# A change to a kernel

A Trainium2 kernel in raw Bass. Each change is traced through the code before it is run; then its result is given, and at the end why.

## The inputs

From the reference program:

~~~python
kernel_name = 'mk_decoder_postln_d2_seqx_r4_bc47c2'
~~~

The reference program's inputs, by name, type and shape:

~~~text
x: float32 [8, 100, 256]
ctx_1024: float32 [8, 361, 256]
mask_Bx1xSxS2_ik1: int32 [8, 1, 100, 361]
L0_attn_Wa_w: float32 [64, 256]
L0_attn_Wa_b: float32 [64]
L0_attn_B_w: float32 [64, 256]
L0_attn_C_w: float32 [256, 64]
L0_attn_D_w: float32 [256, 256]
L0_xattn_Wq: float32 [256, 256]
L0_xattn_bq: float32 [256]
L0_xattn_Wk: float32 [256, 256]
L0_xattn_bk: float32 [256]
L0_xattn_Wv: float32 [256, 256]
L0_xattn_bv: float32 [256]
L0_xattn_Wo: float32 [256, 256]
L0_xattn_bo: float32 [256]
L0_ffn_gate_w: float32 [8, 256]
L0_ffn_expert_w: float32 [8, 256, 256]
L0_ffn_expert_b: float32 [8, 256]
L0_ffn_combine_w: float32 [256, 256]
L1_attn_norm_w: float32 [4, 256]
L1_attn_W_in: float32 [4, 1024, 256]
L1_attn_conv_w: float32 [4, 512, 4]
L1_attn_conv_b: float32 [4, 512]
L1_attn_W_x: float32 [4, 96, 512]
L1_attn_W_dt: float32 [4, 512, 64]
L1_attn_b_dt: float32 [4, 512]
L1_attn_A_log: float32 [4, 512, 16]
L1_attn_D: float32 [4, 512]
L1_attn_W_out: float32 [4, 256, 512]
L1_xattn_Wq: float32 [256, 256]
L1_xattn_bq: float32 [256]
L1_xattn_Wk: float32 [256, 256]
L1_xattn_bk: float32 [256]
L1_xattn_Wv: float32 [256, 256]
L1_xattn_bv: float32 [256]
L1_xattn_Wo: float32 [256, 256]
L1_xattn_bo: float32 [256]
L1_ffn_clip_x: float32 [1]
L1_ffn_clip_down: float32 [1]
L1_ffn_w_gate: float32 [704, 256]
L1_ffn_w_up: float32 [704, 256]
L1_ffn_w_down: float32 [256, 704]
~~~

## The kernel

This version passes the check below. Parts that the changes do not touch are left out, as marked.

~~~python
from contextlib import ExitStack
import concourse.bass as bass
from concourse import mybir
ALU = mybir.AluOpType
ACT = mybir.ActivationFunctionType
F32 = mybir.dt.float32
BF16 = mybir.dt.bfloat16
I32 = mybir.dt.int32
AX = mybir.AxisListType
RMAX = bass.bass_isa.ReduceOp.max
B, S, D = 8, 100, 256
SK = 361
# ... lines 13 to 20 left out
NL = 4
DI = 512
CD = DI // P
RK, NS, DC = 64, 16, 4
G = 2
GB = B // G
GT = GB * S
I = 704
IC = 8
# ... lines 30 to 36 left out
SET_EXP_LN = 6
SET_EXP_TANH = 0
SET_SILU = 18
SET_SOFTPLUS = 24
SEGMENT = 4
NQ = NS // SEGMENT
# ... lines 43 to 46 left out
UNITS = NQ * CD
LAG_R = 2
BX, HS = 3, 4
# ... lines 50 to 52 left out
AT = {
# ... lines 54 to 66 left out
    "G": 11,
# ... lines 68 to 79 left out
    "1XT": 9,
    "1Q": 14,
    "1R": 3,
    "1S": 0,
    "1C": 4,
    "1O": (8, 5),
    "1N": (9, 6),
# ... lines 87 to 120 stand in the diff
    "vX": 6,
    "gX": 7,
    "pK": (7, 8),
    "aK": (8, 9),
    "pV": (9, 10, 11),
    "vV": (10, 11, 12),
    "pXT": 12,
# ... lines 128 to 131 left out
AHEAD = {
    "aQ": 97,
    "gN": 99,
    "aH": 100,
    "pT": 101,
    "aT": 101,
    "pX": (105, 106, 107, 108, 135, 135, 142, 146),
    "aC": (111, 111, 112, 112),
    "vC": (112, 113),
    "aS": 115,
    "pB": 119,
    "pD": (121, 122, 123, 124),
    "aD": 134,
# ... lines 145 to 149 left out
def wait(eng, sem, value):
    if isinstance(value, int) and value <= 0:
        return
    eng.wait_ge(sem, value)
# ... lines 154 to 161 left out
class Region:
    def __init__(self, tensor, at=0):
        self.t, self.at = tensor, at
    def take(self, *shape, dtype=F32):
# ... lines 166 to 169 left out
        a = self.t[:, self.at:self.at + words]
        self.at += words
# ... lines 172 to 180 left out
class AttnRows:
# ... lines 182 to 186 left out
    def take_scores(self, region):
        self.es = region.take(2 * QUAD, SKP)
        self.aT = region.take(2, QUAD * KC * S)
# ... lines 190 to 199 left out
def decoder(nc, inp, out):
    ctx = ExitStack()
    with ctx:
# ... lines 203 to 207 left out
        psf = ps[:, :, :].rearrange("p k n -> p (k n)")
# ... lines 209 to 251 left out
        bbc, cbc = mam.take(NQ, SEGMENT * GT), mam.take(NQ, SEGMENT * GT)
        delta, xc, sz = [None, None], [None, None], [None, None]
        delta[1] = mam.take(CD, GT)
        taps = mam.take(3, DC, P)
        mam.at += CD * GT - 3 * DC * P
        dx = mam.take(CD, GT)
        bx = mam.take(BX, SEGMENT * GT)
        hs = mam.take(HS, SEGMENT * GT)
        y2_at = mam.at
        y2 = mam.take(CD, GT)
        xc[1], sz[1] = (mam.take(CD, GT) for _ in range(2))
        assert front.at <= mam.at
        idle_start = mam.at
        idle = Region(arena, idle_start)
        delta[0], xc[0], sz[0] = (mam.take(CD, GT) for _ in range(3))
        htok = mam.take(GB, D)
        hT = mam.take(KD, GT)
        tail = Region(arena, max(mam.at, front.at))
        dbc = tail.take(GT)
        w_in = tail.take(KD, 2 * DI)
        w_x = tail.take(CD, RK + 2 * NS)
        w_dt = tail.take(DI)
        idle_end = tail.at
        w_out = tail.take(CD, D)
        small = tail.take(KD + CD * DC + 2 * CD + CD * NS)
        nw, cvw, cvb = small[:, 0:KD], small[:, KD:KD + CD * DC], small[:, 18:22]
        bdt, alog = small[:, 22:26], small[:, 26:]
        aneg = tail.take(2, CD * NS)
        dsk = tail.take(2, CD)
        dgd = tail.take(CD, P)
        assert tail.at <= WORDS, tail.at
# ... lines 283 to 288 left out
        ffn = Region(arena, back.at)
# ... lines 290 to 305 left out
        assert idle.at <= idle_end, (idle.at, idle_end)
        assert ffn.at <= idle_start, (ffn.at, idle_start)
        bc_dram = nc.dram_tensor("bc_scratch", (G, 2, NS, GT), F32)
# ... lines 309 to 329 left out
        def pre(g, at):
            k, r = divmod(g - at, H)
            return (k + 1,) if r == 0 and 0 <= k + 1 < B else ()
        def fin(g, at):
            k, r = divmod(g - at, H)
# ... lines 335 to 338 left out
        def keys_at(g, layer):
            for c in range(KD):
                if layer == 0:
                    for b in pre(g, AT["K"][c]):
                        yield b, c
                    continue
# ... lines 345 to 347 left out
        def values_at(g, layer):
            for kc in range(KC):
                if layer == 1:
                    for b in pre(g, AT["1V"][kc]):
                        yield b, kc
                    continue
# ... lines 354 to 365 left out
        class Attn:
            def __init__(self, layer, rows):
# ... lines 368 to 375 left out
                self.aT = rows.aT
# ... lines 377 to 403 left out
            def order(self):
# ... lines 405 to 428 left out
                for g in self.steps:
                    n, i = divmod(g - QUAD, QUAD)
# ... lines 431 to 438 left out
                    if g == AHEAD["pT"]:
                        yield from ((0, "mT0"), (0, "mT1"))
                    for e in range(2 * CD):
                        if g == AHEAD["pX"][e]:
# ... lines 443 to 457 left out
            def bank(self, b, name):
                if (b, name) not in self.place:
                    return p_bank(ROUNDS - 1, "a" + name)
# ... lines 461 to 465 left out
            def wait_full(self, eng, b, name):
                if (b, name) not in self.place:
                    p_full(eng, ROUNDS - 1, "a" + name)
                else:
                    eng.wait_ge(self.prod_full, self.place[b, name] + 1)
            def wait_free(self, eng, b, name):
# ... lines 472 to 475 left out
                if self.layer == 1 and k in (1, 2):
                    out_read_wait(eng, ROUNDS - 1)
                wait(eng, self.prod_free[k % 3], k // 3)
# ... lines 479 to 532 left out
        def norm_root(pool, par, many=1, table=stat):
            G_ = nc.gpsimd
            st = table[0:S, par:par + many]
# ... lines 536 to 561 left out
        def table(act, which):
            act.add_instruction(mybir.InstLoadActFuncSet(
                name=nc.get_next_instruction_name(), act_func_set_id=which, engine=mybir.EngineType.Activation))
# ... lines 565 to 594 left out
        def head_of(qd, i):
            c, e = divmod(qd, 2)
            return 8 * c + 2 * i + e
        def pe_scores(pe, a, n):
            if a.layer == 0 and n == 0:
                pe.wait_ge(xt_ready, B)
            b, qd = divmod(n, QUADS)
# ... lines 602 to 605 left out
            if a.layer == 1 and n == 0:
                pe.wait_ge(m_scan, 2 * UNITS * ROUNDS)
                wait_c(pe, UNITS * ROUNDS - 1)
            wait(pe, a.exp_ready if a.layer == 0 else a.max_ready, n * QUAD)
# ... lines 610 to 613 left out
        def pe_probs(pe, a, n, r):
            b, qd = divmod(n, QUADS)
            name = f"T{qd}{r}"
            a.wait_free(pe, b, name)
            for k in range(QUAD):
                i, kc = divmod(r * QUAD + k, KC)
# ... lines 620 to 627 left out
        def pe_values(pe, a, n):
            b, qd = divmod(n, QUADS)
            for r in range(KC):
                a.wait_read(pe, b, f"T{qd}{r}")
            if qd == 0:
                a.wait_read(pe, b, "V2")
                wait(pe, a.cT_ready, b)
            share = a.share
            for kc in range(KC):
                for i in range(QUAD):
                    last = mm(ps[32 * i:32 * i + 32, 4, qd // share * S:(qd // share + 1) * S],
                              a.vv[:, b % 2, kc * H + head_of(qd, i), :],
                              a.aT[:, n % 2, (i * KC + kc) * S:(i * KC + kc + 1) * S],
# ... lines 641 to 691 left out
        def pe_attn(pe, a, steps):
            for g in steps:
                n, i = divmod(g, QUAD)
# ... lines 695 to 705 left out
                if a.layer == 0:
                    for b in pre(g, AT["Q"]):
                        pe_q(pe, a, b, b % 2)
                    if g == AHEAD["pT"]:
                        pm_turn(pe, 0)
                    for e in range(2 * CD):
                        if g == AHEAD["pX"][e]:
# ... lines 713 to 735 left out
        def pe_attn_last(pe, a):
            for n in LAST_QUADS:
                if has_quad(n):
                    pe_scores(pe, a, n)
                if n < 2:
                    pm_out(pe, ROUNDS - 1, n)
# ... lines 742 to 774 left out
        def pe_xt(pe, b):
# ... lines 776 to 778 left out
            elif b == 0:
                pe.wait_ge(h_ready, G)
# ... lines 781 to 785 left out
        def act_k(act, a, b, par, c):
            n = f"K{c}"
            a.wait_full(act, b, n)
            if c == 0:
                wait(act, a.s_full, (b - 1) * QUADS)
            nc.scalar.activation(a.kT[:, par, c], ps[:, a.bank(b, n), 0:SK], ACT.Identity,
                                 bias=bk[:, c:c + 1], scale=1.0).then_inc(a.freed(b, n), 1)
        def act_exp(act, a, v):
            n, i = divmod(v, QUAD)
            act.wait_ge(a.max_ready, 2 * n + i // 2 + 1)
            nc.scalar.activation(a.es[0:S, v % 8, 0:SK], ps[0:S, i, 0:SK], ACT.Exp,
                                 bias=hstat[0:S, n % 2, 0, i:i + 1], scale=1.0,
                                 accum_out=hstat[0:S, n % 2, 1, i:i + 1]).then_inc(a.exp_ready, 1)
        def sum_at(n, i):
            c, e = divmod(n % QUADS, 2)
            k = 8 * c + 2 * i + 1 - e
            return slice(k, k + 1)
        def act_exp_last(act, a, v):
            n, i = divmod(v, QUAD)
            act.wait_ge(a.max_ready, v + 1)
            e = a.es[0:S, v % 8, 0:SK]
            nc.scalar.activation(e, e, ACT.Exp, bias=hstat[0:S, n % 2, 0, i:i + 1], scale=-1.0,
                                 accum_out=rsum[0:S, n // QUADS % 2, sum_at(n, i)]).then_inc(a.exp_ready, 1)
        def act_probs(act, a, n, r):
            b, qd = divmod(n, QUADS)
            name = f"T{qd}{r}"
            a.wait_full(act, b, name)
            wait(act, a.av_full, n - 1)
            nc.scalar.activation(a.aT[:, n % 2, r * QUAD * S:(r + 1) * QUAD * S], ps[:, a.bank(b, name), 0:QUAD * S],
                                 ACT.Copy).then_inc(a.freed(b, name), 1)
        def act_turn(act, a, b, name, dst, scale=1.0):
            a.wait_full(act, b, name)
            nc.scalar.activation(dst, ps[:, a.bank(b, name), 0:KD * S], ACT.Copy, scale=scale).then_inc(a.freed(b, name), 1)
        def act_attn(act, a, steps):
            for g in steps:
                n, i = divmod(g, QUAD)
# ... lines 822 to 831 left out
                if a.layer == 0:
                    if g == AHEAD["aQ"]:
                        am_square_first(act)
                        am_rates(act, 0)
                    if g == AHEAD["aH"]:
                        am_scale(act, 0, 0)
                    if g == AHEAD["aT"]:
                        am_turned(act, 0)
                    for c in range(CD):
                        if g == AHEAD["pX"][CD + c]:
                            am_z(act, 0, 0, c)
                        if g == AHEAD["pX"][c]:
                            am_raw(act, c)
                        if g == AHEAD["aC"][c]:
                            am_tap(act, c)
                    if g == AHEAD["aS"]:
                        table(act, SET_SILU)
                        am_silu(act, 0, 0)
                        table(act, SET_EXP_TANH)
                    if g == AHEAD["pB"]:
                        am_dbc(act, 0)
# ... lines 853 to 855 left out
                    if g == AHEAD["aD"]:
                        table(act, SET_SOFTPLUS)
                        am_soft_first(act)
                        table(act, SET_EXP_TANH)
                    for b in fin(g, AT["XT"]):
                        act_turn(act, a, b, "XT", a.x2T[:, b % 2])
                    for b in fin(g, AT["LG"]):
                        st = stat[0:S, b % 2]
                        act.wait_ge(a.lg_ready, b + 1)
                        nc.scalar.activation(probs[0:S, b % 2], ps[0:S, a.bank(b, "LG"), 0:E], ACT.Exp,
                                             bias=st[:, 12:13], scale=1.0,
                                             accum_out=st[:, 13:14]).then_inc(a.freed(b, "LG"), 1)
                    for j in range(E // 2):
                        for b in fin(g, AT["E"][j]):
                            a.wait_full(act, b, f"E{j}")
                            wait(act, a.so_free, b * 4 + j - 1)
# ... lines 872 to 878 stand in the diff
            for n in LAST_QUADS:
                for g in quad_steps(n)[:3]:
                    if has_head(g):
                        act_exp_last(act, a, g)
                        if n == B * QUADS - 1:
                            act_probs(act, a, n - 1, g % QUAD)
                if n == B * QUADS:
                    for r in range(KC):
                        act_probs(act, a, n - 1, r)
                for g in quad_steps(n):
                    for h in range(2):
                        if g == AT["1k"][h]:
                            am_keep(act, ROUNDS - 1, 1, h)
# ... lines 892 to 904 left out
                if n == 2 * QUADS:
                    act.wait_ge(ld_ffn, 16 * 4)
                    nc.scalar.activation(clip[:, :], clip[:, :], ACT.Exp, scale=-1.0).then_inc(f_sig, 1)
# ... lines 908 to 923 left out
        def pool_attn(pool, a):
            for g in a.steps:
                n, i = divmod(g, QUAD)
                if a.layer == 0:
# ... lines 928 to 930 left out
                    for at in ("N1", "N2"):
                        for b in fin(g, AT[at]):
# ... lines 933 to 946 left out
                else:
# ... lines 948 to 956 left out
                    if g in PIECES_AT:
                        quantise_piece(pool, PIECES_AT.index(g))
# ... lines 959 to 982 left out
        def dve_v(dve, a, b, par, kc):
# ... lines 984 to 986 left out
            if kc == 0:
                wait(dve, a.av_full, (b - 1) * QUADS)
# ... lines 989 to 1038 left out
        def dve_quad(dve, a, g):
            n, i = divmod(g, QUAD)
# ... lines 1041 to 1068 left out
        def dve_mix(dve, a, b, par, j):
# ... lines 1070 to 1074 left out
            for e in (2 * j, 2 * j + 1):
                src = so[0:S, j % 2, (e % 2) * D:(e % 2 + 1) * D]
                if e == 0:
                    step(nc.vector.tensor_scalar(m, src, pr[:, 0:1], None, ALU.mult))
                    continue
# ... lines 1080 to 1085 left out
        def dve_resid(dve, a, b):
# ... lines 1087 to 1092 left out
            if a.layer == 1:
                dve.wait_ge(a.in_ready, min(b + 3, B))
                wait(dve, a.x_ready, b - 1)
            norm_start(b % 2, z)
        def query_rows(dve, a, b):
            t = a.x1[0:S, b % 2]
            p_read(dve, ROUNDS - G + b // GB, f"O{b % GB // 2}")
# ... lines 1100 to 1103 left out
            wait(dve, a.in_ready, b - 1)
            wait(dve, a.x_ready, b - 3)
            norm_start(b % 2, t)
        def dve_attn(dve, a, steps):
            V = nc.vector
            for g in steps:
# ... lines 1110 to 1122 left out
                if a.layer == 0:
                    for b in pre(g, AT["Qc"]):
                        dve_q(dve, a, b, b % 2)
                    for k in range(2):
                        if g == AHEAD["vC"][k]:
# ... lines 1128 to 1138 left out
                    for b in fin(g, AT["G"]):
# ... lines 1140 to 1150 left out
                    if g == AHEAD["vU"][0]:
                        vm_first(dve)
                        vm_half(dve, 0, 0)
                    if g == AHEAD["vU"][1]:
                        vm_half(dve, 0, 1)
# ... lines 1156 to 1197 left out
        m_exp, m_bx, m_scan, m_cmd, m_cmp, m_red = (sem(n) for n in (
            "m_exp", "m_bx", "m_scan", "m_cmd", "m_cmp", "m_red"))
        m_skip, m_y2, m_zero = sem("m_skip"), sem("m_y2"), sem("m_zero")
        m_root, m_conv, m_soft = sem("m_root"), sem("m_conv"), sem("m_soft")
        m_taps = sem("m_taps")
        m_yt, m_yb = sem("m_yt"), sem("m_yb")
        ROUNDS = G * NL
# ... lines 1205 to 1207 left out
        for r in range(ROUNDS):
            if r:
                ORDER += [(r - 1, "O0"), (r - 1, "O1")]
            if r + 1 < ROUNDS:
                ORDER += [(r + 1, n) for n in PREP]
        ORDER += [(ROUNDS - 1, "a" + n) for n in ("K0", "K1", "V0", "V1", "V2", "XT", "Q0", "Q1")]
        ORDER += [(ROUNDS - 1, "O0"), (ROUNDS - 1, "O1")]
# ... lines 1215 to 1224 left out
        def p_free(eng, m, n):
            if first(m, n):
                attn[0].wait_free(eng, 0, "m" + n)
            else:
                wait(eng, m_free[place[m, n] % 2], place[m, n] // 2)
# ... lines 1230 to 1241 left out
        def turned_rows(c):
            at = y2_at + min((c + 1) * GT, CD * GT - GB * P)
            return arena[:, at:at + GB * P]
        def on_dve(u):
            return u % UNITS in DVE_C
        def dve_halves(unit, half):
            full, u = divmod(unit, UNITS)
            n = full * len(DVE_C) + sum(1 for k in DVE_C if k < u)
            return 2 * n + (half + 1 if on_dve(u) else 0)
        def pool_units(unit):
            return unit + 1 - dve_halves(unit, 1) // 2
        def wait_c(eng, unit):
            if on_dve(unit):
                eng.wait_ge(m_cmd, dve_halves(unit, 1))
            else:
                eng.wait_ge(m_cmp, pool_units(unit))
        def half_at(k):
            return (k % 2) * 1024
# ... lines 1260 to 1267 left out
        def sp_rows_out(sp, m, g):
            p_read(sp, m, "DB")
            sp.dma_start(bc_dram[g].rearrange("a r t -> (a r) t"), dbc[RK:RK + 2 * NS, :]).then_inc(m_bcout, 16)
            sp.wait_ge(m_bcout, 16 * m + 16)
        def row_source(g, which, nq):
            src = bc_dram[g, which, nq * SEGMENT:(nq + 1) * SEGMENT, :].rearrange("(o r) t -> o (r t)", o=1)
            return src.to_broadcast([P, SEGMENT * GT])
        def sp_b_rows(sp, m, g, nq):
            if m:
                sp.wait_ge(m_bx, UNITS * m - NQ + nq + 1)
            sp.dma_start(bbc[:, nq], row_source(g, 0, nq)).then_inc(m_bin[nq], 16)
        def sp_c_rows(sp, m, g, nq):
            if m:
                wait_c(sp, UNITS * m - NQ + nq)
            sp.dma_start(cbc[:, nq], row_source(g, 1, nq)).then_inc(m_cin[nq], 16)
        def sp_rows_in(sp, m, g):
            sp_b_rows(sp, m, g, 0)
            for nq in range(1, NQ):
                sp_b_rows(sp, m, g, nq)
                sp_c_rows(sp, m, g, nq - 1)
            sp_c_rows(sp, m, g, NQ - 1)
        def wait_c_rows(eng, unit):
            if unit % UNITS < NQ:
                eng.wait_ge(m_cin[unit % NQ], 16 * (unit // UNITS + 1))
        def mam_sync(sp):
# ... lines 1293 to 1299 left out
            for m in range(ROUNDS):
                l, g = divmod(m, G)
# ... lines 1302 to 1308 left out
                if m + 1 < ROUNDS:
# ... lines 1310 to 1319 left out
        def pm_in(pe, m, e):
            if e == (2 if m else 0):
                pe.wait_ge(ld_w, 80 * (m // G + 1))
                p_read(pe, m, "T0")
                p_read(pe, m, "T1")
            n = f"X{e}"
            p_free(pe, m, n)
# ... lines 1327 to 1334 stand in the diff
            y3 = ps[:, p_bank(m, n), 0:GT].rearrange("p (b t) -> p b t", b=GB)
            x3 = xc[m % G][:, c].rearrange("p (b t) -> p b t", b=GB)
            for s in range(DC):
                last = mm(y3[:, :, s:S], taps[:, c - 1, DC - 1 - s], x3[:, :, 0:S - s], s == 0, s == DC - 1)
            last.then_inc(m_full, 1)
        def pm_dbc(pe, m):
            p_free(pe, m, "DB")
            for k, c in enumerate((2, 3, 0, 1)):
                if k % 2 == 0:
                    pe.wait_ge(m_xc, 2 * m + k // 2 + 1)
                last = mm(ps[0:RK + 2 * NS, p_bank(m, "DB"), 0:GT], w_x[:, c, :], xc[m % G][:, c], k == 0, k == CD - 1)
# ... lines 1346 to 1352 left out
        def pm_reduce(pe, unit):
            m, u = divmod(unit, UNITS)
            c, nq = divmod(u, NQ)
            if nq == 0:
                wait(pe, m_y2, CD * m + c - 1)
            wait_c(pe, unit)
            if c < CD - 1:
                if nq == 0:
                    mm(ps[0:S, 4 + c % 2, :], identb[0:1, 1:S + 1],
                       identb[0:1, :].rearrange("p (o t) -> p o t", o=1).to_broadcast([1, GB, P]), True, False)
                for j in range(SEGMENT):
                    for b in range(GB):
                        last = nc.tensor.matmul(ps[0:S, 4 + c % 2, b * P:(b + 1) * P],
                                                hs[:, unit % HS, j * GT + b * S:j * GT + (b + 1) * S], ident[:, :],
                                                is_transpose=True, start=False,
                                                stop=nq == NQ - 1 and j == SEGMENT - 1 and b == GB - 1)
                last.then_inc(m_red, 1)
                return
            for j in range(SEGMENT):
                last = mm(ps[:, 4 + c % 2, 0:GT], ident[:, :], hs[:, unit % HS, j * GT:(j + 1) * GT],
                          nq == 0 and j == 0, False)
            if nq == NQ - 1:
                pe.wait_ge(m_skip, m // G + 1)
                last = mm(ps[:, 4 + c % 2, 0:GT], dgd[:, c], xc[m % G][:, c], False, True)
            last.then_inc(m_red, 1)
        def pm_back(pe, m, c):
            pe.wait_ge(m_yt, (CD - 1) * m + c + 1)
            pe.wait_ge(m_skip, m // G + 1)
            o = ps[:, 4 + c % 2, 0:GT]
            mm(o, dgd[:, c], xc[m % G][:, c], True, False)
# ... lines 1383 to 1386 left out
        def pm_out(pe, m, h):
            pe.wait_ge(ld_wo, 16 * (m // G + 1))
# ... lines 1389 to 1391 left out
            for b in (2 * h, 2 * h + 1):
                o = ps[0:S, p_bank(m, n), (b % 2) * D:(b % 2 + 1) * D]
                mm(o, ident[0:S, 0:S], xm[:, (m % G) * GB + b, :], True, False)
# ... lines 1395 to 1413 left out
        def guest_act(act, u):
            a = attn[1]
            for c in range(KD):
                if u == LAST["aK"][c]:
                    act_k(act, a, 0, 0, c)
            if u == LAST["aXT"]:
                act_turn(act, a, 0, "XT", a.x2T[:, 0])
        def guest_pool(pool, u):
            a = attn[1]
            if u == LAST["gZ"]:
                pool.wait_ge(m_y2, CD * (ROUNDS - 1))
                nc.gpsimd.memset(a.vv[:, :, :, :], 0.0).then_inc(m_zero, 1)
                p_read(pool, ROUNDS - G, "O0")
# ... lines 1427 to 1433 left out
        def guest_dve(dve, u):
            a = attn[1]
            if u == LAST["vX"]:
                dve.wait_ge(guest_in, 1)
                norm_start(0, a.x1[0:S, 0])
                norms.ended += 1
            for kc in range(KC):
                if u == LAST["vV"][kc]:
                    if kc == 0:
                        dve.wait_ge(m_zero, 1)
                    dve_v(dve, a, 0, 0, kc)
            if u == LAST["vQ"]:
                dve_mask(dve, a, 0, 0)
                dve_q(dve, a, 0, 0)
        def mam_pe(pe):
            for m in range(ROUNDS):
                for u in range(UNITS):
                    for e in range(CD, 2 * CD):
                        if m and u == AT["pX"][e] - UNITS:
# ... lines 1453 to 1456 left out
                    if m + 1 == ROUNDS:
                        guest_pe(pe, u)
                    if m + 1 < ROUNDS:
                        if u == AT["pT"]:
                            pm_turn(pe, m + 1)
                        if u == AT["pX"][2]:
# ... lines 1463 to 1466 left out
                        for e in (1, 0, *range(CD, 2 * CD)):
                            if u == AT["pX"][e]:
                                pm_in(pe, m + 1, e)
                        if u == AT["pY1"]:
                            pm_conv(pe, m + 1, 1)
                    if UNITS * m + u >= LAG_R:
                        pm_reduce(pe, UNITS * m + u - LAG_R)
                    for c in range(CD - 1):
                        if u == AT["pY"][c]:
                            pm_back(pe, m, c)
                    if m + 1 < ROUNDS:
# ... lines 1478 to 1482 left out
            for r in range(LAG_R):
                pm_reduce(pe, UNITS * ROUNDS - LAG_R + r)
# ... lines 1485 to 1499 left out
        def am_tap(act, c):
            p_read(act, 0, f"X{c}")
            nc.scalar.activation(xc[0][:, c], dx[:, c], ACT.Identity, bias=cvb[:, c:c + 1],
                                 scale=cvw[:, DC * c + DC - 1:DC * c + DC]).then_inc(m_acc, 1)
        def am_raw_step(act, c):
            n = f"D{c}"
            p_full(act, 0, n)
            nc.scalar.activation(delta[0][:, c], ps[:, p_bank(0, n), 0:GT], ACT.Identity, bias=bdt[:, c:c + 1],
                                 scale=1.0).then_inc(p_done(0, n), 1)
        def am_soft_first(act):
            for c in range(CD):
                p_read(act, 0, f"D{c}")
            nc.scalar.activation(delta[0][:, :], delta[0][:, :], ACT.Softplus).then_inc(m_soft, 1)
        def am_square(act, m, g):
            if m < 2:
                act.wait_ge(attn[0].out_ready, B)
            for b in range(GB):
                if m >= 2:
                    p_full(act, m - 2, f"O{b // 2}")
                astep.mark(nc.scalar.activation(htok[0:S, b], am_rows(m, g, b), ACT.Square,
                                                accum_out=msq[0:S, b:b + 1]))
            astep.settle()
            astep.mark(nc.scalar.activation(msq[0:S, 4:8], msq[0:S, 0:4], ACT.Ln, bias=cst[0:S, 0:1], scale=1.0 / D))
            astep.settle()
            nc.scalar.activation(msq[0:S, 8:12], msq[0:S, 4:8], ACT.Exp, scale=-0.5).then_inc(m_rs, 1)
        def am_keep(act, m, g, h):
            n = f"O{h}"
            p_full(act, m, n)
            for b in (2 * h, 2 * h + 1):
                last = nc.scalar.activation(xm[:, g * GB + b, :], ps[0:S, p_bank(m, n), (b % 2) * D:(b % 2 + 1) * D],
                                            ACT.Copy)
            last.then_inc(p_done(m, n), 1)
        def am_scale(act, m, g):
            act.wait_ge(m_rstd, 5 * m + 5)
# ... lines 1534 to 1542 stand in the diff
                n = f"T{k}"
                p_full(act, m, n)
                nc.scalar.activation(hT[:, k], ps[:, p_bank(m, n), 0:GT], ACT.Identity,
                                     scale=nw[:, k:k + 1]).then_inc(p_done(m, n), 1)
        def am_conv(act, m, g, c):
            n = f"X{c}"
            p_full(act, m, n)
            nc.scalar.activation(xc[g][:, c], ps[:, p_bank(m, n), 0:GT], ACT.Identity, bias=cvb[:, c:c + 1],
                                 scale=cvw[:, DC * c + DC - 1:DC * c + DC]).then_inc(m_acc, 1)
        def am_raw_x(act, m, g, c):
            n = f"X{c}"
            p_full(act, m, n)
            nc.scalar.activation(xc[g][:, c], ps[:, p_bank(m, n), 0:GT], ACT.Copy).then_inc(p_done(m, n), 1)
        def am_conv_out(act, m, g, c):
            n = f"Y{c}"
            p_full(act, m, n)
            nc.scalar.activation(xc[g][:, c], ps[:, p_bank(m, n), 0:GT], ACT.Identity, bias=cvb[:, c:c + 1],
                                 scale=1.0).then_inc(p_done(m, n), 1)
        def am_taps(act, m, l, c):
            act.wait_ge(ld_w, 80 * (l + 1))
            if m and c == 2:
                p_full(act, m, "Y1")
# ... lines 1565 to 1572 stand in the diff
        def am_z(act, m, g, c):
            n = f"X{CD + c}"
            p_full(act, m, n)
            nc.scalar.activation(sz[g][:, c], ps[:, p_bank(m, n), 0:GT], ACT.Copy).then_inc(p_done(m, n), 1)
        def am_silu(act, m, g):
            if m == 0:
                act.wait_ge(m_conv, CD)
                nc.scalar.activation(xc[g][:, :], xc[g][:, :], ACT.Silu).then_inc(m_xc, 2)
                return
            for names, c in ((("Y2", "Y3"), 2), (("X0", "Y1"), 0)):
                for n in names:
                    p_read(act, m, n)
                nc.scalar.activation(xc[g][:, c:c + 2], xc[g][:, c:c + 2], ACT.Silu).then_inc(m_xc, 1)
        def am_silu_z(act, m, g):
            for c in range(CD):
                p_read(act, m, f"X{CD + c}")
            nc.scalar.activation(sz[g][:, :], sz[g][:, :], ACT.Silu).then_inc(m_sz, 1)
        def am_dbc(act, m):
            p_full(act, m, "DB")
            wait(act, m_bcout, 16 * m)
            nc.scalar.activation(dbc[0:RK + 2 * NS, :], ps[0:RK + 2 * NS, p_bank(m, "DB"), 0:GT],
                                 ACT.Copy).then_inc(p_done(m, "DB"), 1)
        def am_soft(act, m, g, c):
            n = f"D{c}"
            p_full(act, m, n)
            nc.scalar.activation(delta[g][:, c], ps[:, p_bank(m, n), 0:GT], ACT.Softplus, bias=bdt[:, c:c + 1],
                                 scale=1.0).then_inc(p_done(m, n), 1)
        def am_rates(act, l):
            act.wait_ge(ld_w, 80 * (l + 1))
            nc.scalar.activation(aneg[:, l % 2], alog, ACT.Exp).then_inc(m_alog, 1)
        def am_skip(act, m, l):
            act.wait_ge(ld_w, 80 * (l + 1))
            wait(act, m_red, UNITS * m)
# ... lines 1606 to 1695 stand in the diff
            pool.wait_ge(m_rs, m + 1)
            nc.gpsimd.tensor_scalar(t, s[:, 0:4], 1.0 / D, LN_EPS, ALU.mult, ALU.add).then_inc(m_rstd, 1)
            nc.gpsimd.tensor_tensor(tmp, r0, r0, ALU.mult).then_inc(m_rstd, 1)
            pool.wait_ge(m_rstd, 5 * m + 2)
            nc.gpsimd.tensor_tensor(tmp, t, tmp, ALU.mult).then_inc(m_rstd, 1)
            pool.wait_ge(m_rstd, 5 * m + 3)
            nc.gpsimd.tensor_scalar(tmp, tmp, -0.5, 1.5, ALU.mult, ALU.add).then_inc(m_rstd, 1)
# ... lines 1703 to 1720 left out
        def gm_rates(pool, l):
            pool.wait_ge(m_alog, l + 1)
            nc.gpsimd.tensor_scalar(aneg[:, l % 2], aneg[:, l % 2], -1.0, -SLOWEST, ALU.mult, ALU.min).then_inc(m_aneg, 1)
        def gm_delta(pool, m, g, c):
            if m == 0:
                pool.wait_ge(m_soft, 1)
            else:
                p_read(pool, m, f"D{c}")
                pool.wait_ge(m_bx, UNITS * (m - 1) + NQ * (c + 1))
            nc.gpsimd.tensor_tensor(dx[:, c], delta[g][:, c], xc[g][:, c], ALU.mult).then_inc(m_dx, 1)
            pool.wait_ge(m_dx, CD * m + c + 1)
            nc.gpsimd.memset(delta[g][:, c].rearrange("p (b t) -> p b t", b=GB)[:, :, 0:1], RESET).then_inc(m_first, 1)
        def gm_bx(pool, unit):
            m, u = divmod(unit, UNITS)
            c, nq = divmod(u, NQ)
            if c == 0:
                pool.wait_ge(m_bin[nq], 16 * (m + 1))
            wait(pool, m_scan, 2 * (unit - BX + 1))
            nc.gpsimd.tensor_tensor(
                bx[:, unit % BX].rearrange("p (j t) -> p j t", j=SEGMENT),
                bbc[:, nq].rearrange("p (j t) -> p j t", j=SEGMENT),
                dx[:, c].rearrange("p (o t) -> p o t", o=1).to_broadcast([P, SEGMENT, GT]),
                ALU.mult).then_inc(m_bx, 1)
        def gm_c(pool, unit):
            nq = unit % NQ
            pool.wait_ge(m_scan, 2 * unit + 2)
            wait_c_rows(pool, unit)
            h = hs[:, unit % HS]
            nc.gpsimd.tensor_tensor(h, h, cbc[:, nq], ALU.mult).then_inc(m_cmp, 1)
        def mam_pool(pool):
            pool.wait_ge(attn[0].out_ready, B)
            for m in range(ROUNDS):
                l, g = divmod(m, G)
                for u in range(UNITS):
                    unit = UNITS * m + u
                    if m:
                        for c in range(CD):
                            if u == AT["gD"][c] - UNITS:
                                gm_delta(pool, m, g, c)
                    if m + 1 < ROUNDS:
# ... lines 1761 to 1765 left out
                    if m + 1 < ROUNDS and u == AT["gN"]:
                        gm_rstd(pool, m + 1)
                    if unit + 2 < UNITS * ROUNDS:
                        gm_bx(pool, unit + 2)
                    if not on_dve(u):
                        gm_c(pool, unit)
                    if m + 1 == ROUNDS:
                        guest_pool(pool, u)
        def vm_conv(dve, m, g):
            dve.wait_ge(m_acc, m + CD)
            n = "X0"
            for s in range(1, DC):
                a3 = xc[g][:, 0].rearrange("p (b t) -> p b t", b=GB)[:, :, s:S]
                x3 = ps[:, p_bank(m, n), 0:GT].rearrange("p (b t) -> p b t", b=GB)[:, :, 0:S - s]
                k = DC - 1 - s
                ins = nc.vector.scalar_tensor_tensor(a3, x3, cvw[:, k:k + 1], a3, ALU.mult, ALU.add)
                if s < DC - 1:
                    vstep.mark(ins)
                    vstep.settle()
                else:
                    ins.then_inc(p_done(m, n), 1)
# ... lines 1787 to 1800 left out
        def vm_first(dve):
            attn[0].wait_read(dve, B - 1, "E3")
            dve.wait_ge(m_bx, 1)
        def vm_half(dve, unit, h):
            nq = unit % NQ
            k = 2 * unit + h
            w = slice(h * 2 * GT, (h + 1) * 2 * GT)
            a = psf[:, half_at(k):half_at(k) + 2 * GT]
            y = hs[:, unit % HS, w]
            dve.wait_ge(m_exp, k + 1)
            if on_dve(unit):
                nc.vector.tensor_tensor_scan(a, a, bx[:, unit % BX, w], 0.0, ALU.mult, ALU.add).then_inc(m_scan, 1)
                dve.wait_ge(m_scan, k + 1)
                wait_c_rows(dve, unit)
# ... lines 1815 to 1825 stand in the diff
                dve.wait_ge(m_sz, m + 1)
                if m:
                    p_full(dve, m - 1, "O1")
            if c < CD - 1:
                dve.wait_ge(m_yb, (CD - 1) * m + c + 1)
            else:
                dve.wait_ge(m_red, UNITS * m + NQ * CD)
            nc.vector.tensor_tensor(y2[:, c], ps[:, 4 + c % 2, 0:GT], sz[g][:, c], ALU.mult).then_inc(m_y2, 1)
# ... lines 1834 to 1854 stand in the diff
        xo2 = sem("xo2")
        def attn1_sync(sp):
            a = attn[1]
            sp.wait_ge(m_y2, CD * (ROUNDS - 1))
            for b in range(2):
                load_ctx(sp, a, b, b)
            sp.wait_ge(m_y2, CD * ROUNDS)
# ... lines 1862 to 1877 left out
        def attn1_pool(pool):
            a = attn[1]
            pool.wait_ge(m_bx, UNITS * ROUNDS)
# ... lines 1881 to 1901 left out
        FU = G * IC
# ... lines 1903 to 1937 left out
        def ffn_pe(pe):
# ... lines 1939 to 1946 left out
            for n in range(FU):
                g, c = divmod(n, IC)
                if c == 0:
                    pe.wait_ge(f_xq, g + 1)
                wait(pe, f_sil, n - DEEP + 1)
                wait(pe, f_h, n - DEEP + 1)
# ... lines 1953 to 1979 left out
        def chunk_pair(rows_, n):
            g, c = divmod(n, IC // 2)
            return rows_[0:IP, 2 * c:2 * c + 2, g * GT:(g + 1) * GT]
        def ffn_act(act):
            table(act, SET_SILU)
            for g in range(G):
                act.wait_ge(f_xr, g + 1)
                nc.scalar.activation(xqT[:, :, g * GT:(g + 1) * GT], xT5[:, :, g * GT:(g + 1) * GT], ACT.Identity,
                                     bias=unround, scale=1.0).then_inc(f_xq, 1)
            act.wait_ge(f_sg, 1)
            for n in range(FU):
                act.wait_ge(f_gu, n + 1)
                wait(act, f_h, n - DEEP + 1)
                nc.scalar.activation(sil[0:IP, n % DEEP], ps[0:IP, n % DEEP, 0:GT], ACT.Silu,
                                     scale=sg[:, n % IC:n % IC + 1]).then_inc(f_sil, 1)
            for n in range(FU // 2):
                act.wait_ge(f_r1, n + 1)
                nc.scalar.activation(chunk_pair(hq, n), chunk_pair(hh, n), ACT.Identity, bias=unround[0:IP],
                                     scale=1.0).then_inc(f_r2, 1)
            for b in range(B - 2):
# ... lines 2000 to 2003 left out
                nc.scalar.activation(fo[0:S, b % 4], zpair[b // 2 % 3][:, b % 2], ACT.Identity, bias=st[:, 11:12],
                                     scale=st[:, 9:10]).then_inc(f_out, 1)
# ... lines 2006 to 2019 left out
        def weight_scale(dve, w):
            f, _, scale, inv, _ = weights[w]
            if w == 0:
                dve.wait_ge(ld_ffn, 16 * 4)
            step(nc.vector.tensor_reduce(scale, f, AX.X, ALU.max, apply_absolute_value=True))
            step(nc.vector.tensor_scalar(scale, scale, 1.0 / QMAX, None, ALU.mult))
            nc.vector.reciprocal(inv, scale).then_inc(f_scaled, 1)
        def quantise_piece(pool, k):
            G_ = nc.gpsimd
            w, k = divmod(k, 6)
            half, pass_ = divmod(k, 3)
# ... lines 2031 to 2046 left out
        def activation_scale(dve, k, scale, inv):
            dve.wait_ge(f_amaxed, k + 1)
            step(nc.vector.scalar_tensor_tensor(scale, ps[:, 7, P:P + 1], 1.0 / QMAX, clip[:, k:k + 1], ALU.mult,
                                                ALU.mult))
            step(nc.vector.reciprocal(inv, scale))
        def h_peak(dve, n):
            g, c = divmod(n, IC)
# ... lines 2054 to 2056 left out
        def ffn_dve(dve):
# ... lines 2058 to 2063 left out
            for g in range(G):
# ... lines 2065 to 2071 left out
            for n in range(FU):
                g, c = divmod(n, IC)
# ... lines 2074 to 2094 left out
            for p in range(B // 2):
# ... lines 2096 to 2098 left out
                wait(dve, f_out, 2 * p - 4)
# ... lines 2100 to 2138 left out
        def _(pe):
            for g in range(G):
# ... lines 2141 to 2170 left out
        def _(act):
# ... lines 2172 to 2176 left out
            for g in range(G):
                act.wait_ge(ab_full, g + 1)
                nc.scalar.activation(
                    dec[0:NST, g * GT:(g + 1) * GT].rearrange("p (b t) -> p b t", b=GB)[:, :, 1:S],
                    ps[0:NST, 2 * g, 0:GT].rearrange("p (b t) -> p b t", b=GB)[:, :, 1:S],
                    ACT.Sigmoid, bias=wab[0:NST, 0:1], scale=1.0).then_inc(dec_ready, 1)
            table(act, SET_EXP_TANH)
# ... lines 2184 to 2228 left out
        def _(dve):
# ... lines 2230 to 2238 left out
            for b in range(B):
                z = a.zt[0:S, b % 2]
                dve.wait_ge(y_full, b + 1)
                wait(dve, z1_out, b - 1)
# ... lines 2243 to 2313 left out
~~~

## The check

Each version is built for the chip and then run in the instruction-level simulator with its race detector on. The run must end, and the outputs must be finite and agree with the reference within bounds. A version can fail by a data race, a semaphore race, a deadlock, NaN or inf, wrong values, a read of memory that it has not written, or a refusal by the build. The simulator fills memory that was never written with NaN and refuses most reads of bytes that still belong to an earlier tile.

## Change 1, to the kernel above

~~~diff
--- before.py
+++ after.py
@@ -87,34 +87,35 @@
     "1A": (17, 9),
     "1FT": (16, 11),
     "pO": 2,
-    "aK": 2,
-    "aQ": 4,
+    "aQ": 3.0,
+    "aV": 3.5,
     "gN": 4,
-    "aH": 5,
-    "pT": 7,
-    "aT": 6,
-    "pX": (9, 9, 8, 8, 15, 15, 16, 16),
-    "aG": {2: 5, 3: 6, 1: 6},
-    "aX": 7,
-    "aY": 8,
-    "aC": 9,
-    "vC": 10,
-    "aZ": (15, 15, 16, 16),
-    "aV": 3,
-    "aS": 11,
+    "aK": 4.5,
+    "aG": {2: 4.5, 3: 7.0, 1: 7.5},
+    "aH": 5.0,
+    "aHk": 5.5,
+    "pT": 6,
+    "aT": 6.0,
+    "pX": (8, 8, 7, 7, 15, 15, 16, 16),
+    "aX": 6.5,
+    "aY": 8.0,
+    "aR1": 8.5,
+    "aC": 8.5,
+    "vC": 8.5,
+    "pY1": 9,
+    "aY1": 9.5,
+    "aS": 10.5,
     "pB": 11,
-    "aB": 12,
+    "aB": 12.0,
     "pD": (12, 12, 14, 14),
-    "aD": (13, 14),
-    "aA": 10,
+    "aD": (13.0, 14.5),
+    "aZ": (15.5, 15.5, 16.5, 16.5),
+    "aA": 9.5,
     "gA": 15,
     "gD": (14, 15, 16, 17),
-    "vY": (7, 11, 15, 16),
-    "aYT": (5, 9, 13),
-    "pY": (6, 10, 14),
-    "pY1": 10,
-    "aR1": 9,
-    "aY1": 10,
+    "aYT": (5.5, 10.0, 13.5),
+    "pY": (6, 9, 14),
+    "vY": (5.5, 10.5, 14.5, 16.0),
 }
 LAST = {
     "gZ": 3,
@@ -872,7 +873,8 @@
                             nc.scalar.activation(so[0:S, j % 2], ps[0:S, a.bank(b, f"E{j}"), :], ACT.Tanh,
                                                  scale=0.5).then_inc(a.th_ready, 1)
                     if g == AHEAD["aU"]:
-                        am_unit(act, 0)
+                        am_half(act, 0)
+                        am_half(act, 1)
                     for b in fin(g, AT["MT"]):
                         act_turn(act, a, b, "MT", mxT[:, b % 2], 0.5)
         def act_attn_last(act, a):
@@ -1327,8 +1329,9 @@
             for k in range(KD):
                 last = mm(ps[:, p_bank(m, n), 0:GT], w_in[:, k, e * P:(e + 1) * P], hT[:, k], k == 0, k == KD - 1)
             last.then_inc(p_made(m, n), 1)
+        TAPS = (2, 3, 1)
         def pm_conv(pe, m, c):
-            pe.wait_ge(m_taps, m // G + 1)
+            pe.wait_ge(m_taps, (CD - 1) * (m // G) + TAPS.index(c) + 1)
             n = f"Y{c}"
             p_read(pe, m, f"X{c}")
             p_free(pe, m, n)
@@ -1534,9 +1537,6 @@
             for b in range(GB):
                 last = nc.scalar.activation(htok[0:S, b], am_rows(m, g, b), ACT.Identity, scale=nrm4[0:S, b:b + 1])
             last.then_inc(m_h, 1)
-            if m >= 2:
-                am_keep(act, m - 2, g, 0)
-                am_keep(act, m - 2, g, 1)
         def am_turned(act, m):
             act.wait_ge(ld_w, 80 * (m // G + 1))
             for k in range(KD):
@@ -1565,8 +1565,7 @@
             for k in range(DC):
                 last = nc.scalar.activation(taps[:, c - 1, k], ident[:, :], ACT.Identity,
                                             scale=cvw[:, DC * c + k:DC * c + k + 1])
-            if c == 1:
-                last.then_inc(m_taps, 1)
+            last.then_inc(m_taps, 1)
         def am_turned_sums(act, m, c):
             act.wait_ge(m_red, UNITS * m + NQ * (c + 1))
             nc.scalar.activation(turned_rows(c)[0:S, :], ps[0:S, 4 + c % 2, :], ACT.Copy).then_inc(m_yt, 1)
@@ -1606,90 +1605,93 @@
             for c in range(CD):
                 last = nc.scalar.activation(dgd[:, c], ident[:, :], ACT.Identity, scale=dsk[:, l % 2, c:c + 1])
             last.then_inc(m_skip, 1)
-        def am_unit(act, unit):
+        def am_half(act, k):
+            unit, h = divmod(k, 2)
             m, u = divmod(unit, UNITS)
             c, nq = divmod(u, NQ)
             l, g = divmod(m, G)
-            if nq == 0:
+            if nq == 0 and h == 0:
                 act.wait_ge(m_first, CD * m + c + 1)
                 if c == 0 and g == 0:
                     act.wait_ge(m_aneg, l + 1)
-            for h in range(2):
-                k = 2 * unit + h
-                if unit:
-                    if on_dve(unit - 1):
-                        act.wait_ge(m_cmd, dve_halves(unit - 1, h))
-                    else:
-                        act.wait_ge(m_scan, k - 1)
-                for j in range(2):
-                    n = c * NS + nq * SEGMENT + 2 * h + j
-                    last = nc.scalar.activation(psf[:, half_at(k) + j * GT:half_at(k) + (j + 1) * GT],
-                                                delta[g][:, c], ACT.Exp, scale=aneg[:, l % 2, n:n + 1])
-                last.then_inc(m_exp, 1)
+            if k >= 2:
+                before, bh = divmod(k - 2, 2)
+                if on_dve(before):
+                    act.wait_ge(m_cmd, dve_halves(before, bh))
+                else:
+                    act.wait_ge(m_scan, k - 1)
+            for j in range(2):
+                n = c * NS + nq * SEGMENT + 2 * h + j
+                last = nc.scalar.activation(psf[:, half_at(k) + j * GT:half_at(k) + (j + 1) * GT],
+                                            delta[g][:, c], ACT.Exp, scale=aneg[:, l % 2, n:n + 1])
+            last.then_inc(m_exp, 1)
         def mam_act(act):
             table(act, SET_EXP_LN)
             for m in range(ROUNDS):
-                l, g = divmod(m, G)
-                ng = 1 - g
-                for u in range(UNITS):
-                    if m or u:
-                        am_unit(act, UNITS * m + u)
-                    for c in range(CD - 1):
-                        if u == AT["aYT"][c]:
-                            am_turned_sums(act, m, c)
-                    for c in range(CD):
-                        if m and u == AT["aZ"][c] - UNITS:
-                            am_z(act, m, g, c)
-                    if u == AT["aV"]:
-                        table(act, SET_SILU)
-                        am_silu_z(act, m, g)
-                        table(act, SET_EXP_LN)
-                    if u == AT["aK"] and g == 0:
-                        am_skip(act, m, l)
-                    if m + 1 == ROUNDS:
-                        if u == AT["aH"]:
-                            am_keep(act, m - 1, ng, 0)
-                            am_keep(act, m - 1, ng, 1)
-                        guest_act(act, u)
-                        continue
-                    if u == AT["aQ"]:
-                        am_square(act, m + 1, ng)
-                    if u == AT["aH"]:
-                        am_scale(act, m + 1, ng)
-                    if u == AT["aT"]:
-                        am_turned(act, m + 1)
-                    for c in (2, 3, 1):
-                        if u == AT["aG"][c] and (m == 0 or g == 1):
-                            am_taps(act, m, l + g, c)
-                    for c in (2, 3):
-                        if u == AT["aX"]:
-                            am_raw_x(act, m + 1, ng, c)
-                    for c in (2, 3):
-                        if u == AT["aY"]:
-                            am_conv_out(act, m + 1, ng, c)
-                    if u == AT["aR1"]:
-                        am_raw_x(act, m + 1, ng, 1)
-                    if u == AT["aC"]:
-                        am_conv(act, m + 1, ng, 0)
-                    if u == AT["aY1"]:
-                        am_conv_out(act, m + 1, ng, 1)
-                    for c in range(CD):
-                        if u == AT["aZ"][c]:
-                            am_z(act, m + 1, ng, c)
-                    if u == AT["aS"]:
-                        table(act, SET_SILU)
-                        am_silu(act, m + 1, ng)
-                        table(act, SET_EXP_LN)
-                    if u == AT["aB"]:
-                        am_dbc(act, m + 1)
-                    for k in range(2):
-                        if u == AT["aD"][k]:
-                            table(act, SET_SOFTPLUS)
-                            for c in (2 * k, 2 * k + 1):
-                                am_soft(act, m + 1, ng, c)
-                            table(act, SET_EXP_LN)
-                    if u == AT["aA"] and g == 1:
-                        am_rates(act, l + 1)
+                for k in range(2 * UNITS):
+                    if m or k >= 2:
+                        am_half(act, 2 * UNITS * m + k)
+                    am_between(act, m, k / 2)
+                    if m + 1 == ROUNDS and k % 2:
+                        guest_act(act, k // 2)
+        def am_between(act, m, at):
+            l, g = divmod(m, G)
+            ng = 1 - g
+            for c in range(CD - 1):
+                if at == AT["aYT"][c]:
+                    am_turned_sums(act, m, c)
+            for c in range(CD):
+                if m and at == AT["aZ"][c] - UNITS:
+                    am_z(act, m, g, c)
+            if at == AT["aV"]:
+                table(act, SET_SILU)
+                am_silu_z(act, m, g)
+                table(act, SET_EXP_LN)
+            if at == AT["aK"] and g == 0:
+                am_skip(act, m, l)
+            if m + 1 == ROUNDS:
+                if at == AT["aHk"]:
+                    am_keep(act, m - 1, ng, 0)
+                    am_keep(act, m - 1, ng, 1)
+                return
+            if at == AT["aQ"]:
+                am_square(act, m + 1, ng)
+            if at == AT["aH"]:
+                am_scale(act, m + 1, ng)
+            if at == AT["aHk"] and m + 1 >= 2:
+                am_keep(act, m - 1, ng, 0)
+                am_keep(act, m - 1, ng, 1)
+            if at == AT["aT"]:
+                am_turned(act, m + 1)
+            for c in TAPS:
+                if at == AT["aG"][c] and (m == 0 or g == 1):
+                    am_taps(act, m, l + g, c)
+            for c in (2, 3):
+                if at == AT["aX"]:
+                    am_raw_x(act, m + 1, ng, c)
+            for c in (2, 3):
+                if at == AT["aY"]:
+                    am_conv_out(act, m + 1, ng, c)
+            if at == AT["aR1"]:
+                am_raw_x(act, m + 1, ng, 1)
+            if at == AT["aC"]:
+                am_conv(act, m + 1, ng, 0)
+            if at == AT["aY1"]:
+                am_conv_out(act, m + 1, ng, 1)
+            if at == AT["aS"]:
+                table(act, SET_SILU)
+                am_silu(act, m + 1, ng)
+                table(act, SET_EXP_LN)
+            if at == AT["aB"]:
+                am_dbc(act, m + 1)
+            for k in range(2):
+                if at == AT["aD"][k]:
+                    table(act, SET_SOFTPLUS)
+                    for c in (2 * k, 2 * k + 1):
+                        am_soft(act, m + 1, ng, c)
+                    table(act, SET_EXP_LN)
+            if at == AT["aA"] and g == 1:
+                am_rates(act, l + 1)
         def gm_rstd(pool, m):
             s = msq[0:S]
             t, r0, tmp = s[:, 12:16], s[:, 8:12], s[:, 16:20]
@@ -1815,11 +1817,6 @@
                 nc.vector.tensor_tensor(y, a, cbc[:, nq, w], ALU.mult).then_inc(m_cmd, 1)
             else:
                 nc.vector.tensor_tensor_scan(y, a, bx[:, unit % BX, w], 0.0, ALU.mult, ALU.add).then_inc(m_scan, 1)
-        def vm_unit(dve, unit):
-            wait(dve, m_red, unit - HS + 1)
-            dve.wait_ge(m_bx, unit + 1)
-            for h in range(2):
-                vm_half(dve, unit, h)
         def vm_y(dve, m, c):
             l, g = divmod(m, G)
             if c == 0:
@@ -1834,21 +1831,22 @@
         def mam_dve(dve):
             dve.wait_ge(attn[0].out_ready, B)
             for m in range(ROUNDS):
-                g = m % G
-                ng = 1 - g
-                for u in range(UNITS):
-                    if m or u:
-                        vm_unit(dve, UNITS * m + u)
-                    if m + 1 == ROUNDS:
-                        guest_dve(dve, u)
+                for k in range(2 * UNITS):
+                    unit, h = UNITS * m + k // 2, k % 2
+                    if m or k >= 2:
+                        if h == 0:
+                            wait(dve, m_red, unit - HS + 1)
+                            dve.wait_ge(m_bx, unit + 1)
+                        vm_half(dve, unit, h)
+                    if m + 1 == ROUNDS and h == 1:
+                        guest_dve(dve, k // 2)
                     for c in range(CD):
-                        if u == AT["vY"][c]:
+                        if k / 2 == AT["vY"][c]:
                             vm_y(dve, m, c)
-                        if m and u == AT["vY"][c] - UNITS:
+                        if m and k / 2 == AT["vY"][c] - UNITS:
                             vm_y(dve, m - 1, c)
-                    if m + 1 < ROUNDS:
-                        if u == AT["vC"]:
-                            vm_conv(dve, m + 1, ng)
+                    if m + 1 < ROUNDS and k / 2 == AT["vC"]:
+                        vm_conv(dve, m + 1, 1 - m % G)
             vm_y(dve, ROUNDS - 1, CD - 1)
         guest_in = sem("guest_in")
         axm = sb("axm", [P, B])
~~~

### Trace

1. Inventory, in diff order.
- `AT`: half steps for the ACT and DVE events. pT 7→6, pX[0..3] (9,9,8,8)→(8,8,7,7), pY1 10→9, pY[1] 10→9, aYT[1]=10.0. New `aHk`.
- `aU`: `am_half(0)`, `am_half(1)` replace `am_unit`.
- `pm_conv`: the `m_taps` threshold becomes per chunk, through `TAPS`.
- `am_scale`: loses the two `am_keep` calls. These free the O0/O1 banks.
- `am_taps`: increments `m_taps` on each call.
- `am_half`, `am_between`, `mam_act`: the exp stream is split by half.
- `vm_unit` is removed. `mam_dve` runs by half, with vY (5.5, 10.5, 14.5, 16.0) and vC 8.5.

2. Do all events still fire? `k / 2` runs 0, 0.5, ... 15.5, and every float in the table is exact. `aZ` = 16.5 fires at 0.5 of the next round (`at == AT["aZ"][c] - UNITS`), above the last-round return. `vY[3]` = 16.0 fires at k=0 with `m` nonzero, and the final one is the trailing `vm_y(ROUNDS-1, CD-1)`. At m=0, k=0 and 1 are skipped because the prelude issued them. All events fire once.

3. `am_half` waits. For k=2·unit+h, `divmod(k-2, 2)` gives (unit-1, h), so `dve_halves(unit-1, h)` and `m_scan >= k-1` are the old values. k=0 and 1 have no such wait, as with old unit 0. `m_first` and `m_aneg` are waited at h=0, and ACT is FIFO, so h=1 is covered. PSUM halves are columns 0..799 (banks 0,1) and 1024..1823 (banks 2,3), as before. On DVE, `m_red` and `m_bx` are waited at h=0 and cover h=1.

4. `m_taps`. ACT makes taps at m=0 (layer 0) and m=1,3,5 (layers 1,2,3), in time order 4.5 (c=2), 7.0 (c=3), 7.5 (c=1). The totals are 3, 6, 9, 12. `pm_conv(1,2)` waits 1, `pm_conv(1,1)` waits 3, `pm_conv(2,2)` waits 3+1=4, `pm_conv(7,1)` waits 9+3=12. Only ACT increments. Can a new tap overwrite one still read? At c=2 ACT runs `p_full(act, m, "Y1")`; Y1 is the last conv of round m on the in-order PE, and c=3 and c=1 follow on ACT. Closed. Whether SP also waits on `m_taps` lies in omitted lines.

5. `am_keep` moved to 5.5. Old: `am_keep(m'-2, g)` with m'=m+1. New: `am_keep(m-1, ng)` when m+1>=2. Same arguments; m=0 is skipped, m=1 keeps round 0, m=7 keeps round 6. PE's T0/T1 at u=6 follow O0/O1 in `ORDER`, so `p_free` waits for these keeps. ACT reaches 5.5 after half 11, which needs DVE half 9. DVE half 9 needs `m_bx` 5 and earlier reductions, so nothing from PE u=6. No cycle.

6. DVE now stops at 5.5 in `vm_y(0)` for `m_yb`, which comes from PE u=6. PE u=6 needs ACT 5.0 (scale), 5.5 (keep, turned sums) and `pm_reduce(4)`. The turned sums wait for `m_red` 4, which is `pm_reduce(3)` at PE u=5. Unit 4's bx and C products need nothing from DVE past half 11. `m_sz` comes at 3.5 and O1 is full from PE pO=2. It proceeds.

7. Suspicious pair: pY[1]=9, but aYT[1]=10.0. PE at u=9 runs the Y1 conv, then `pm_reduce(7)`, then blocks in `pm_back(1)` until ACT reaches 10.0. What does ACT need on the way?
- 8.0: Y2/Y3, after X2/X3 at u=7.
- 8.5: X1/X0, from PE u=8.
- 9.5: Y1, issued at u=9 before the block.
- Half 20: DVE half 18, which needs `m_red` 9-4+1=6, i.e. `pm_reduce(5)` at PE u=7, and `m_bx` 10, issued at Pool u=7.
- 10.0: `m_red` 8, which `pm_reduce(7)` gives before `pm_back`.

DVE passes `vm_conv` at 8.5 with `m_acc` from ACT 8.5, behind half 17, which needs only DVE half 15. So ACT arrives and PE is released. `vm_y(1)` at 10.5 then gets `m_yb`.

8. Taps against PE u=7. Conv 3 waits for ACT 7.0. ACT needs X2/X3 at 6.5, and half 14 needs DVE half 12 (`m_red` 3). X2/X3 precede the conv through `p_read(X)`. The four omitted lines place the convs; either interleaving leaves X3 independent of tap 3. Tap 1 at 7.5 precedes the Y1 conv at u=9.

9. Later events. DB needs `m_xc` from 10.5 and PE issues it at 11. D0/D1 at 12 are read at 13.0. Turned sums 2 at 13.5 need `pm_reduce(11)` at u=13, and `pm_back(2)` is at 14. `pm_reduce(12)` waits for `m_y2` 2, from `vm_y(1)` at 10.5. D2/D3 at 14 are read at 14.5, then X4/X5 at 15 are read at 15.5, and X6/X7 at next u=0 are read at 0.5. DVE at k=0 waits for `m_red` 16m, given by PE u=1. `pm_reduce(15)` there needs unit 15 only; Pool's preceding `gm_bx(17)` needs `m_scan` 30, already past. No cycle.

10. Memory under the new timing. The turned rows sit at y2 offsets 400..911, 800..1311, 1088..1599. Turned 1 overlaps turned 0, but `pm_back(0)` completes on PE before `pm_reduce(7)`, whose increment ACT waits for. The Trainium skill's TensorE page says matmuls complete in program order. Turned 2 is likewise after `pm_back(1)`. `vm_y(2)` writes 800..1199, over turned 2's start, after `m_yb` 3. `xc[ng]` is rewritten at 6.5 after X2's `p_full`, hence after the previous round's final reduction.

11. PSUM collisions. ACT reads bank 5 at 10.0 while PE is parked at `pm_back(1)`. At 5.5 ACT reads bank 4 while PE writes bank 5. Bank 4 is reused at unit 8 after `m_y2`. The skill's PSUM page makes two engines on one bank and quadrant at once an error; each pair here has a wait.

12. `am_square` at 3.0 now precedes `am_silu_z` and `am_skip`. It needs O0/O1 from PE u=2, which needs `vm_y(m-1,3)` at DVE k=0. Its `msq` overwrite follows `am_scale`'s earlier wait on `m_rstd`. Pool gN at 4 gets `m_rs` from 3.0, and the scale at 5.0 follows. `am_skip` at 4.5 still precedes `pm_back(0)`, its first user.

13. Last round. Pool at u=3 waits for O0 of round 6 to be read, that is ACT 5.5. Pool has issued `gm_bx(5)` before blocking. ACT half 11 needs only DVE half 9, and turned sums 0 need `pm_reduce(3)`. Released. `guest_act` after odd k keeps its old place; K1 comes from PE u=8 and V0 is issued at PE u=9 before `pm_back(1)`. DVE guest V0 at 10.5 precedes `vm_y(1)`, and both are served. The rest of the guest Pool code is omitted.

14. Weighing. No operand shape, engine or memory size changes; the edit reschedules the code and refines one semaphore. The riskiest point is PE's wait at u=9 for ACT 10.0 and the turned-row overlap beside it; `m_red >= UNITS*m + NQ*(c+1)` in `am_turned_sums` closes both. What remains is omitted SP, `PREP` and guest code. The forecast is a pass.

Verdict before the run: it passes the check (chance of passing: 87 in 100).

### Result

The version deadlocked.

~~~text
DeadlockException: Deadlock detected!
simulate(): machine quiescent with 56 timeline(s) still parked — deadlock:
  core 0 I-10528: parked on SemWait { wait: SyncWait { sync_type: semaphore, id: 199, ant_name: Some("m_scan"), wait_mode: sem_ge_imm, wait_value: Some(34), wait_reg: None }, receive_overhead_ns: 35 }
  core 0 I-12741: parked on SemWait { wait: SyncWait { sync_type: semaphore, id: 202, ant_name: Some("m_red"), wait_mode: sem_ge_imm, wait_value: Some(16), wait_reg: None }, receive_overhead_ns: 7 }
  core 0 I-144: parked on SemWait { wait: SyncWait { sync_type: semaphore, id: 179, ant_name: Some("m_free6"), wait_mode: sem_ge_imm, wait_value: Some(9), wait_reg: None }, receive_overhead_ns: 0 }
  core 0 I-2652: parked on SemWait { wait: SyncWait { sync_type: semaphore, id: 179, ant_name: Some("m_free6"), wait_mode: sem_ge_imm, wait_value: Some(8), wait_reg: None }, receive_overhead_ns: 29 }
[cut]
~~~

## Trying a fix

Step 2 is wrong that all events fire. The change dropped the `aZ` loop between `aY1` and `aS`; `am_between` keeps only the `- UNITS` form, which fires for 16.5 alone. The two 15.5 entries never call `am_z`, so X4 and X5 are never read. The message, which is cut, fits round 1. With the left-out `ORDER`, `m_free6 >= 8` is likely PE in `pm_in` for X6, waiting for X4's bank at u=0; `>= 9` is likely SP waiting for X6. PE thus never reaches `pm_reduce(15)`. DVE, after half 32, waits in `vm_y(0, 3)` for `m_red >= 16`. `m_scan` stays at 33, so a wait for 34, likely Pool's `gm_bx(19)`, hangs. The repair must read X4 and X5; restoring the loop does that, at 15.5. No other event was dropped.

~~~diff
--- before.py
+++ after.py
@@ -1679,4 +1679,7 @@
             if at == AT["aY1"]:
                 am_conv_out(act, m + 1, ng, 1)
+            for c in range(CD):
+                if at == AT["aZ"][c]:
+                    am_z(act, m + 1, ng, c)
             if at == AT["aS"]:
                 table(act, SET_SILU)
~~~

At 15.5 ACT reads X4 and X5 into `sz[ng]` and frees their banks, so PE can issue X6 and X7 and then the last reductions. The old contents of `sz[ng]` were last used by `vm_y` at DVE k=0; ACT's half 31 waits for a later DVE half, so the overwrite is ordered. The main remaining risk is a fault first met from round 1 on, in the moved keeps, taps or guest work, which this deadlock would have hidden. Chance of passing: 85 in 100.

The patched version passed the check.

The run confirms that the missing `aZ` branch was the fault; the patched version was not run on a chip. The patch cures it, keeps the half-step schedule and gives up nothing. "X4 and X5 are never read" holds from round 1 on: `act_attn` reads round 0's through `am_z(act, 0, 0, c)`. Which engine parked where, and X6's place in `ORDER`, stay guesses at left-out lines. No other place needs mending.

## Why change 1 failed

The rule comes from the code: `p_free` waits for `m_free[place[m, n] % 2]` to reach `place[m, n] // 2`, so one missing `p_done` increment stops every later product in that bank. For a z chunk, `am_z` carries that increment and also fills `sz`. Before the change `if u == AT["aZ"][c]` made the call. A chip would hang too, since no other instruction makes the increment (not run).

The trace in hindsight. Step 2 failed. It tested `aZ` = 16.5 against `at == AT["aZ"][c] - UNITS`, then declared "All events fire once" without trying the 15.5 entries, for which that branch yields -0.5. Step 9 repeated the error with "X4/X5 at 15 are read at 15.5": no printed line of the failing `am_between` compares `at` with `AT["aZ"][c]` itself. Step 1 had already missed it: its entry for `am_between` and `mam_act` names only the split of the exp stream and leaves out the dropped branch. Listing the removed `if u == AT[...]` branches beside the added ones would have shown the gap.

Consequences elsewhere: step 6 took `m_sz` at 3.5 as given, though from round 1 on `am_silu_z` needs X4 and X5 read. Step 9's "`m_red` 16m, given by PE u=1" fails for round 1, as PE most likely stops at u=0. Its "X6/X7 at next u=0 are read at 0.5" falls with it. Its closing "No cycle" does not rule out a deadlock, since a wait for an increment that nothing makes hangs without any cycle. Step 14's claim that the edit only reschedules and refines one semaphore is false; it also deletes a bank release.

To carry over. When a scheduling loop is rewritten or moved into a helper, pair every removed event branch with an added one and evaluate each table entry against the surviving conditions, including entries on both sides of the wrap. A missing branch that carries a bank's release stops the producer at a later use of that bank.
